# A change to a kernel

A Trainium2 kernel in raw Bass. Each change is traced through the code before it is run; then its result is given, and at the end why.

## The inputs

The reference program's inputs, by name, type and shape:

~~~text
x: float32 [16, 112, 256]
ctx_1024: float32 [16, 375, 256]
mask_BxSxS2_ik0: int32 [16, 112, 375]
L0_attn_w_qkv: float32 [256, 768]
L0_attn_w_out: float32 [256, 256]
L0_attn_pos_bias: float32 [44, 16]
L0_attn_scale_embed: float32 [44, 16]
L0_attn_if_gain: float32 [16]
L0_xattn_wq: float32 [256, 1024]
L0_xattn_wk: float32 [256, 1024]
L0_xattn_wv: float32 [256, 1024]
L0_xattn_wo: float32 [1024, 256]
L0_xattn_bo: float32 [256]
L0_xattn_w1: float32 [256, 1024]
L0_xattn_b1: float32 [1024]
L0_xattn_w2: float32 [1024, 256]
L0_xattn_b2: float32 [256]
L0_xattn_ln1_g: float32 [256]
L0_xattn_ln1_b: float32 [256]
L0_xattn_ln2_g: float32 [256]
L0_xattn_ln2_b: float32 [256]
L0_ffn_W_up: float32 [64, 1024]
L0_ffn_A_up: float32 [64, 64, 32]
L0_ffn_B_up: float32 [64, 64, 32]
L0_ffn_scale_up: float32 [1]
L0_ffn_bias_up: float32 [4096]
L0_ffn_W_down: float32 [64, 4096]
L0_ffn_A_down: float32 [64, 32, 64]
L0_ffn_B_down: float32 [64, 32, 64]
L0_ffn_scale_down: float32 [1]
L0_ffn_bias_down: float32 [1024]
L1_attn_A: float32 [128, 128]
L1_attn_B_w: float32 [128, 256]
L1_attn_B_b: float32 [128]
L1_attn_C_w: float32 [256, 128]
L1_attn_C_b: float32 [256]
L1_attn_D_w: float32 [256, 256]
L1_attn_D_b: float32 [256]
L1_attn_s_w1: float32 [128, 256]
L1_attn_s_b1: float32 [128]
L1_attn_s_w2: float32 [128, 128]
L1_attn_s_b2: float32 [128]
L1_attn_g_w: float32 [256, 256]
L1_attn_g_b: float32 [256]
L1_xattn_Wq: float32 [256, 256]
L1_xattn_Wk: float32 [256, 256]
L1_xattn_Wv: float32 [256, 256]
L1_ffn_Wg: float32 [16, 256]
L1_ffn_We_gate: float32 [16, 128, 256]
L1_ffn_We_up: float32 [16, 128, 256]
L1_ffn_We_down: float32 [16, 256, 128]
L1_ffn_Ws_gate: float32 [512, 256]
L1_ffn_Ws_up: float32 [512, 256]
L1_ffn_Ws_down: float32 [256, 512]
L1_ffn_Wsg: float32 [1, 256]
L2_attn_Wl: float32 [256, 256]
L2_attn_Wr: float32 [256, 256]
L2_attn_att_l: float32 [1, 32]
L2_attn_att_r: float32 [1, 32]
L2_attn_Wf: float32 [256, 256]
L2_attn_ln_gamma: float32 [256]
L2_attn_ln_beta: float32 [256]
L2_xattn_Wq: float32 [256, 256]
L2_xattn_bq: float32 [256]
L2_xattn_Wk: float32 [256, 256]
L2_xattn_bk: float32 [256]
L2_xattn_Wv: float32 [256, 256]
L2_xattn_bv: float32 [256]
L2_xattn_qn_scale: float32 [256]
L2_xattn_qn_bias: float32 [256]
L2_xattn_kn_scale: float32 [256]
L2_xattn_kn_bias: float32 [256]
L2_xattn_vn_scale: float32 [256]
L2_xattn_vn_bias: float32 [256]
L2_xattn_Wo: float32 [256, 256]
L2_xattn_bo: float32 [256]
L2_ffn_router_w: float32 [8, 256]
L2_ffn_router_b: float32 [8]
L2_ffn_w1: float32 [8, 2048, 256]
L2_ffn_b1: float32 [8, 2048]
L2_ffn_w2: float32 [8, 256, 1024]
L2_ffn_b2: float32 [8, 256]
L3_attn_ln1_g: float32 [256]
L3_attn_ln1_b: float32 [256]
L3_attn_ln2_g: float32 [256]
L3_attn_ln2_b: float32 [256]
L3_attn_ca_sub_w: float32 [2, 768, 256]
L3_attn_ca_Wl_w: float32 [1, 2]
L3_attn_ca_W_w: float32 [768, 256]
L3_attn_ca_B_w: float32 [768, 256]
L3_attn_ca_sub_b: float32 [2, 768]
L3_attn_ca_Wl_b: float32 [1, 2]
L3_attn_ca_W_b: float32 [768]
L3_attn_ca_B_b: float32 [768]
L3_attn_cp_sub_w: float32 [2, 256, 256]
L3_attn_cp_Wl_w: float32 [1, 2]
L3_attn_cp_W_w: float32 [256, 256]
L3_attn_cp_B_w: float32 [256, 256]
L3_attn_cp_sub_b: float32 [2, 256]
L3_attn_cp_Wl_b: float32 [1, 2]
L3_attn_cp_W_b: float32 [256]
L3_attn_cp_B_b: float32 [256]
L3_attn_cf_sub_w: float32 [2, 1024, 256]
L3_attn_cf_Wl_w: float32 [1, 2]
L3_attn_cf_W_w: float32 [1024, 256]
L3_attn_cf_B_w: float32 [1024, 256]
L3_attn_cf_sub_b: float32 [2, 1024]
L3_attn_cf_Wl_b: float32 [1, 2]
L3_attn_cf_W_b: float32 [1024]
L3_attn_cf_B_b: float32 [1024]
L3_attn_cm_sub_w: float32 [2, 256, 1024]
L3_attn_cm_Wl_w: float32 [1, 2]
L3_attn_cm_W_w: float32 [256, 1024]
L3_attn_cm_B_w: float32 [256, 1024]
L3_attn_cm_sub_b: float32 [2, 256]
L3_attn_cm_Wl_b: float32 [1, 2]
L3_attn_cm_W_b: float32 [256]
L3_attn_cm_B_b: float32 [256]
L3_xattn_Wq: float32 [256, 256]
L3_xattn_bq: float32 [256]
L3_xattn_Wk: float32 [256, 256]
L3_xattn_bk: float32 [256]
L3_xattn_Wv: float32 [256, 256]
L3_xattn_bv: float32 [256]
L3_xattn_Wo: float32 [256, 256]
L3_xattn_bo: float32 [256]
L3_ffn_W_fc: float32 [1024, 256]
L3_ffn_ln_w: float32 [1024]
L3_ffn_ln_b: float32 [1024]
L3_ffn_W_proj: float32 [256, 1024]
~~~

## The kernel

This version passes the check below. Parts that the changes do not touch are left out, as marked.

~~~python
from contextlib import ExitStack
import concourse.bass as bass
from concourse import mybir
from concourse.alu_op_type import AluOpType as ALU
F32 = mybir.dt.float32
I32 = mybir.dt.int32
U32 = mybir.dt.uint32
ACT = mybir.ActivationFunctionType
AX = mybir.AxisListType
NB, T, D = 16, 112, 256
S = 375
ST, SP_ = 3, 125
U = 4
NCH = NB // U
N4 = U * T
KD = D // 128
DMA = 16
class Progress:
    def __init__(self, core, name, *steps):
        self.sem = core.semaphore(name)
# ... lines 21 to 26 left out
    def step(self, step, u=0):
        at, count = self.offset[step]
        assert u < count and self.raised % self.per == at + u, (step, u, self.raised)
        self.raised += 1
        return self.sem
    def at(self, c, step, u=0):
        at, count = self.offset[step]
        assert u < count
        return c * self.per + (at + u + 1)
# ... lines 36 to 41 left out
        sb = lambda name, shape, dt=F32: stack.enter_context(nc.sbuf_tensor(name, shape, dt))
        self.x = sb("x", [T, NB, D])
        self.y = sb("y", [128, NB, D])
        self.ident = sb("ident", [128, 128])
        self.stats = sb("stats", [T, NB, 6])
        self.mean = sb("mean", [T, NB])
# ... lines 48 to 50 left out
        self.ones = sb("ones", [128, 128])
        self.mhalf = sb("mhalf", [128, 16])
        self.arena = [sb(f"arena{i}", [128, ARENA]) for i in range(2)]
        self.ps = stack.enter_context(nc.psum_tensor("ps", [128, 8, 512], F32))
        self.context = self.y[0:SP_, NB - 6:NB, :]
        self.constants = stack.enter_context(nc.semaphore("constants"))
    def semaphore(self, name):
        s = self.stack.enter_context(self.nc.semaphore(f"{self.stage}_{name}"))
        self.open.append(s.num)
        return s
# ... lines 61 to 64 left out
    def stand(self, eng):
        eng.sem_inc(self.passed[eng], 1)
ARENA = 13412
EPS = 1e-5
class Arena:
    def __init__(self, core, i):
        self.t, self.at, self.loads = core.arena[i], 0, []
# ... lines 72 to 96 left out
def norm_vector(core, dve, norm, first=U, stop=NB):
# ... lines 98 to 110 left out
def norm_pool(core, norm, first=U, stop=NB):
# ... lines 112 to 117 left out
def twice_vector(core, dve, norm, twice, first=U, stop=NB):
# ... lines 119 to 124 left out
def twice_pool(core, twice, first=U, stop=NB):
# ... lines 126 to 137 left out
def transposes(core, ps, src, rows_, parts):
    for k in range(parts):
        ins = core.nc.tensor.transpose(ps[:, k * rows_:(k + 1) * rows_], src[:, k * 128:(k + 1) * 128],
                                       core.ident[0:rows_, 0:rows_])
    return ins
class Norm:
    STEPS = ("st", "ag", ("eps", 1))
    def __init__(self, core, run, name, rows_=T, eps=EPS, parts=1, units=U):
        self.core, self.rows, self.eps, self.parts, self.units = core, rows_, eps, parts, units
        self.st = run.sbuf(name + "_st", [rows_, units, 6 * parts])
        self.mv = run.sbuf(name + "_mv", [rows_, units, 2])
        self.ve = run.sbuf(name + "_ve", [rows_, units])
        self.rs = run.sbuf(name + "_rs", [rows_, units])
        self.tag = name
    def steps(self, unit_count=None):
        n = self.units
        return ((self.tag + "st", n * self.parts), (self.tag + "ag", n), (self.tag + "eps", 1))
    def vector(self, dve, ve, c, src, ready):
        nc = self.core.nc
        for u in range(self.units):
            ready(u)
            for q in range(self.parts):
                nc.vector.bn_stats(self.st[:, u, 6 * q:6 * q + 6], src(u, q)).then_inc(ve.step(self.tag + "st", u * self.parts + q), 1)
        for u in range(self.units):
            dve.wait_ge(ve.sem, ve.at(c, self.tag + "st", u * self.parts + self.parts - 1))
            self.core.stand(dve)
            nc.vector.bn_aggr(self.mv[:, u, :], self.st[:, u, :]).then_inc(ve.step(self.tag + "ag", u), 1)
        dve.wait_ge(ve.sem, ve.at(c, self.tag + "ag", self.units - 1))
        nc.vector.tensor_scalar(self.ve[:, :], self.mv[:, :, 1], self.eps, None, ALU.add).then_inc(ve.step(self.tag + "eps"), 1)
    def pool(self, pool, ve, po, c):
        pool.wait_ge(ve.sem, ve.at(c, self.tag + "eps"))
        self.core.nc.gpsimd.tensor_tensor(self.rs[:, :], self.ve[:, :], self.core.mhalf[0:self.rows, 0:self.units],
                                                  ALU.pow).then_inc(po.step(self.tag + "rs"), 1)
    def apply(self, out, src, u):
        return self.core.nc.vector.tensor_scalar(out, src, self.mv[:, u, 0:1], self.rs[:, u:u + 1],
                                                 ALU.subtract, ALU.mult)
class L0Banded:
    name = "L0_attn"
    H = 16
    HD = D // H
    HK = H // KD
# ... lines 179 to 191 left out
        self.bias = a.load(every(d[n + "bias"], T), T, self.J * self.H)
# ... lines 193 to 195 left out
        self.scale = a.take(128, self.LEFT + 128 * self.J)
# ... lines 197 to 199 left out
        nc, ps, H, HD, HK, J, NEAR, PAD, GD, NG = core.nc, core.ps, self.H, self.HD, self.HK, self.J, self.NEAR, self.PAD, self.GD, self.NG
        sb, q, following = run.sbuf, self.q, run.following
        NI, RING, CG = J * KD, 8, 4
        xn, xT = sb("xn", [T, U, D]), sb("xT", [128, KD, N4])
# ... lines 204 to 217 left out
        norm, lead, seen = core.semaphore("norm"), core.semaphore("lead"), core.semaphore("seen")
# ... lines 219 to 222 left out
        written = [core.semaphore(f"written{u}") for u in range(U)]
# ... lines 224 to 226 left out
        pe_g, pe_a, pe_o, pe_w = one("tensor", "turned", NG), one("tensor", "aT", 4 * U), one("tensor", "oT", U), one("tensor", "out", U)
        ac_x, ac_q, ac_v, ac_e = one("scalar", "xT", KD), one("scalar", "qk", 2 * KD), one("scalar", "v", U), one("scalar", "exp", U)
        ac_g, ac_a, ac_o = one("scalar", "scores", NG), one("scalar", "aT", 4 * U), one("scalar", "oT", U)
        ve_x, ve_i, ve_g = one("vector", "xn", U), one("vector", "prod", NI), one("vector", "biased", NG)
# ... lines 231 to 296 left out
            pool.wait_ge(ve_x.sem, ve_x.at(0, "xn", U - 1))
# ... lines 298 to 354 left out
                dve.wait_ge(pe_g.sem, pe_g.at(c, "turned", g))
# ... lines 356 to 418 left out
                            dve.wait_ge(pe_x.sem, pe_x.at(c, "xT", KD - 1))
# ... lines 420 to 425 left out
            def turned(c):
                for b in range(KD):
                    act.wait_ge(pe_x.sem, pe_x.at(c, "xT", b))
                    nc.scalar.copy(xT[:, b], ps[:, 6 + b, 0:N4]).then_inc(ac_x.step("xT", b), 1)
# ... lines 430 to 484 left out
            def turn(c):
                for b in range(KD):
                    for u in range(U):
                        if b == 0:
                            ten.wait_ge(ve_x.sem, ve_x.at(c, "xn", u))
                        ins = nc.tensor.transpose(ps[:, 6 + b, u * T:(u + 1) * T], xn[:, u, b * 128:(b + 1) * 128], core.ident[0:T, 0:T])
                    ins.then_inc(pe_x.step("xT", b), 1)
            def qk(c, m):
                if m < KD:
                    ten.wait_ge(ac_x.sem, ac_x.at(c, "xT", KD - 1))
# ... lines 495 to 600 left out
    H, E = 16, 64
    I = H * E
    W = 2
# ... lines 604 to 615 left out
        nc, d, ps, H, E, I, W = core.nc, core.dram, core.ps, self.H, self.E, self.I, self.W
        sb, g = run.sbuf, self.g
# ... lines 618 to 622 left out
        h, hT = sb("h", [T, W, D]), sb("hT", [128, W, KD * T])
        unit = sb("unit", [SP_, N, I])
        sq = sb("sq", [SP_, I])
# ... lines 626 to 628 left out
        norm, zeroed = core.semaphore("norm"), core.semaphore("zeroed")
# ... lines 630 to 633 left out
        ac = Progress(core, "scalar", ("cT0", KD), ("hT", W), ("cT1", KD), ("sq", N), ("qT", W * 2), ("g0", KD), ("g1a", 1), ("kv0", 1),
                      ("g1b", 1), ("oT0", 2), ("kv1", 1), ("oT1", 2))
        ve = Progress(core, "vector", ("xn", W), *lnx.steps(), ("h", W))
# ... lines 637 to 640 left out
        po, po_n, po_r = Progress(core, "pool", ("lnxrs", 1)), Progress(core, "pool_context", ("lncrs", 1)), Progress(core, "pool_root", ("root", N))
# ... lines 642 to 679 left out
                    nc.gpsimd.tensor_tensor(y, y, self.bo, ALU.add).then_inc(po_y.step("bias", u), 1)
# ... lines 681 to 696 left out
                    dve.wait_ge(ve.sem, ve.at(c, "xn", u))
# ... lines 698 to 729 left out
                    dve.wait_ge(ac.sem, ac.at(c, "sq", i))
# ... lines 731 to 739 left out
                    dve.wait_ge(po_y.sem, po_y.at(c, "bias", u))
# ... lines 741 to 760 left out
                    act.wait_ge(pe.sem, pe.at(c, "hT", u))
# ... lines 762 to 896 left out
        self.sem = core.semaphore(name)
        self.count = {n: k + 1 for k, n in enumerate(numbers)}
        self.raised = 0
    def step(self, n):
        self.raised += 1
        assert self.count[n] == self.raised, (n, self.raised)
        return self.sem
    def at(self, n):
        return self.count[n]
# ... lines 906 to 910 left out
    I, F = 32, 64
# ... lines 912 to 922 left out
        n, E, I, F = self.name + "_", self.E, self.I, self.F
# ... lines 924 to 933 left out
        self.up, self.dn = (a.load(d[n + k], 128, E * I) for k in ("up", "down"))
# ... lines 935 to 937 left out
        nc, d, ps, sb = core.nc, core.dram, core.ps, run.sbuf
        G, E, K, I, F, P, R, CG, C, CHUNKS, RING = self.G, self.E, self.K, self.I, self.F, self.P, self.R, self.CG, self.C, self.CHUNKS, self.RING
# ... lines 940 to 943 left out
        xn = flat[0:T, 0:U * D].rearrange("p (u d) -> p u d", u=U)
        xT = flat[:, U * D:U * D + KD * N4].rearrange("p (k n) -> p k n", k=KD)
        rest = run.ahead[1]
        table = rest.take(128, CG, F)
        spread = rest.take(P, K, K * C, E)
# ... lines 949 to 954 left out
        first, count = {}, 0
# ... lines 956 to 959 left out
        norm, lead, folded, rows_out = (core.semaphore(n) for n in ("norm", "lead", "folded", "rows_out"))
# ... lines 961 to 963 left out
        ve = Progress(core, "vector", "xn", "kept")
        pe, ac = Progress(core, "tensor", ("xT", KD), ("lg", 1)), Progress(core, "scalar", ("xT", KD), ("lg", 1))
        pe_t, ve_t = Turns(core, "tensor_turn", range(count)), Turns(core, "vector_turn", range(count))
        ac_t = Turns(core, "scalar_turn", by_scalar)
# ... lines 968 to 1020 left out
                dve.wait_ge(pe.sem, pe.at(c - 1, "xT", KD - 1))
# ... lines 1022 to 1031 left out
                dve.wait_ge(ve_r.sem, ve_r.at(i, "which", C - 1))
                nc.vector.tensor_copy(at[:, :, :].rearrange("p k n -> p n k"), which[:, :, 0:K]).then_inc(ve_r.step("at"), 1)
# ... lines 1034 to 1048 left out
            def turned(name, i):
                n = first[name]
                dve.wait_ge(pe_t.sem, pe_t.at(n))
                nc.vector.tensor_copy(hots[i % 2][:, 0, :], ps[:, even(n), 0:4 * CG]).then_inc(ve_t.step(n), 1)
# ... lines 1053 to 1162 left out
            def turned(name, i):
                n = first[name]
                act.wait_ge(pe_t.sem, pe_t.at(n))
                nc.scalar.copy(hots[i % 2][:, 1, :], ps[:, even(n) + 1, 0:4 * CG]).then_inc(ac_t.step(n), 1)
# ... lines 1167 to 1446 left out
            def keep_turned(c):
                for k in range(KD):
                    act.wait_ge(pe_t.sem, pe_t.at(c, "yT", k))
                    nc.scalar.activation(yT[:, k], ps[:, k, 0:N4], ACT.Identity, bias=self.shift[:, k:k + 1],
                                                 scale=self.gain[:, k:k + 1]).then_inc(ac.step("yT", k), 1)
            def bend(c, first):
                for i in range(HK):
                    act.wait_ge(pe_u.sem, pe_u.at(c, "up", i))
                    if i == 0 and not first:
                        act.wait_ge(pe_o.sem, pe_o.at(c - 1, "out", U - 1))
                        core.stand(act)
                    nc.scalar.activation(hT[:, i], ps[:, i % 4, 0:N4], self.act, bias=self.b1[:, i:i + 1]).then_inc(ac_h.step("act", i), 1)
# ... lines 1459 to 1466 left out
            def turn(c, first):
                for k in range(KD):
                    if not first:
                        ten.wait_ge(ac_h.sem, ac_h.at(c - 1, "act", 4 + k))
                        core.stand(ten)
                    for u in range(U):
                        if k == 0:
                            ten.wait_ge(ve_n.sem, ve_n.at(c, "yn", u))
                        ins = nc.tensor.transpose(ps[:, k, u * T:(u + 1) * T], yn[:, u, k * 128:(k + 1) * 128],
                                                  core.ident[0:T, 0:T])
                    ins.then_inc(pe_t.step("yT", k), 1)
            def widen(c):
                for i in range(HK):
                    if i >= 4:
                        ten.wait_ge(ac_h.sem, ac_h.at(c, "act", i - 4))
                    for k in range(KD):
                        if i == 0:
                            ten.wait_ge(ac.sem, ac.at(c, "yT", 1 if k else 0))
                        ins = nc.tensor.matmul(ps[:, i % 4, 0:N4], self.w1[:, k, i * 128:(i + 1) * 128], yT[:, k],
                                               start=(k == 0), stop=(k == KD - 1))
                    ins.then_inc(pe_u.step("up", i), 1)
            def narrow(c, first):
                for u in range(U):
                    if not first:
                        ten.wait_ge(ve.sem, ve.at(c - 1, "out", u))
                        core.stand(ten)
                    for i in range(HK):
                        if u == 0:
                            ten.wait_ge(ac_h.sem, ac_h.at(c, "act", i))
                        nc.tensor.matmul(ps[0:T, 4 + u, 0:D], hT[:, i, u * T:(u + 1) * T], self.w2[:, i, :],
                                         start=(i == 0), stop=False)
                    nc.tensor.matmul(ps[0:T, 4 + u, 0:D], core.ones[0:1, 0:T], self.b2, start=False, stop=True).then_inc(pe_o.step("out", u), 1)
# ... lines 1499 to 1520 left out
class L1State:
# ... lines 1522 to 1541 left out
    def build(self, core, run):
# ... lines 1543 to 1549 left out
        grown, added = core.semaphore("grown"), core.semaphore("added")
# ... lines 1551 to 1681 left out
class L1Cross:
# ... lines 1683 to 1688 left out
    def build(self, core, run):
# ... lines 1690 to 1697 left out
        norm, lead, wqk_ready = core.semaphore("norm"), core.semaphore("lead"), core.semaphore("wqk")
# ... lines 1699 to 1791 left out
            def turned(n):
                if n >= 2:
                    act.wait_ge(pe_q.sem, pe_q.at(n - 2, "qT"))
                act.wait_ge(pe_x.sem, pe_x.at(n, "xT"))
                nc.scalar.copy(xT[:, n % 2], ps[:, XT, 0:KD * T]).then_inc(ac_x.step("xT"), 1)
# ... lines 1797 to 1831 left out
            def turn(n):
                ten.wait_ge(ve_x.sem, ve_x.at(n, "xn"))
                if n >= 1:
                    ten.wait_ge(ac_x.sem, ac_x.at(n - 1, "xT"))
                transposes(core, ps[:, XT], xn[:, n % 2], T, KD).then_inc(pe_x.step("xT"), 1)
# ... lines 1837 to 1902 left out
class Experts:
    K = 2
    TS = 128
# ... lines 1906 to 1920 left out
    def build(self, core, run):
        self.next_begin(core, run)
        nc, d, ps, E, K, TS, HM, NT, R = core.nc, core.dram, core.ps, self.E, self.K, self.TS, self.HM, self.NT, self.R
        WU, WD, XR, HR, YR, LAG = self.WU, self.WD, self.XR, self.HR, self.YR, self.LAG
# ... lines 1925 to 1940 left out
        J = -(-NB * T // TS)
# ... lines 1942 to 1949 left out
        norm, lead, marked, written = (core.semaphore(n) for n in ("norm", "lead", "marked", "written"))
# ... lines 1951 to 2128 left out
            def turned(i):
                dve.wait_ge(pe_t.sem, pe_t.at(i, "xsT"))
                nc.vector.tensor_copy(xsT[:, i % 2].rearrange("p k s -> p (k s)"), ps[:, i % 2, 0:KD * TS]).then_inc(ve_t.step("xsT"), 1)
# ... lines 2132 to 2298 left out
            def turn(i):
                if i >= 2:
                    ten.wait_ge(ve_t.sem, ve_t.at(i - 2, "xsT"))
                ten.wait_ge(gathered[i % XR], DMA * (i // XR + 1))
                for k in range(KD):
                    ins = nc.tensor.transpose(ps[:, i % 2, k * TS:(k + 1) * TS], xs_at(i)[:, k * 128:(k + 1) * 128], core.ident[:, :])
                ins.then_inc(pe_t.step("xsT"), 1)
# ... lines 2306 to 2345 left out
class L1Experts(Experts):
    name = "L1_ffn"
    E, HM = 16, 1
    R = E + 1
    NT = tiles_for_any(E, Experts.TS)
    WU, WD, XR, XS, HR, YR, LAG = 8, 8, 22, 16, 4, 8, 2
# ... lines 2352 to 2378 left out
    def down(self, w, m):
        return self.packed[:, w, self.UP:self.UP + D]
# ... lines 2381 to 2429 left out
class L2Experts(Experts):
    name = "L2_ffn"
    E, HM = 8, 1024 // 128
    R = E
    NT = tiles_for_any(E, Experts.TS)
    WU, WD, XR, XS, HR, YR, LAG = 2, 2, 4, 0, 2, 4, 1
# ... lines 2436 to 2448 left out
    def pack(np, a):
        part = lambda m: m.swapaxes(-1, -2).reshape(m.shape[0], -1, 128, m.shape[1]).swapaxes(1, 2).reshape(m.shape[0], 128, -1)
        up = np.concatenate([part(a.pop("L2_ffn_w1")), a.pop("L2_ffn_b1").reshape(8, -1, 128).swapaxes(1, 2)], axis=2)
        down = np.concatenate([part(a.pop("L2_ffn_w2")), np.broadcast_to(a.pop("L2_ffn_b2")[:, None, :], (8, 128, D))], axis=2)
# ... lines 2453 to 2459 left out
    def up(self, w, k, m):
        return self.ups[:, w, k * 2048 + m * 128:k * 2048 + (m + 1) * 128]
    def down(self, w, m):
        return self.downs[:, w, m * D:(m + 1) * D]
# ... lines 2464 to 2507 left out
class L2Graph:
    name = "L2_attn"
    H = 8
    HD = D // H
# ... lines 2512 to 2520 left out
    def build(self, core, run):
# ... lines 2522 to 2531 left out
        norm, lead = core.semaphore("norm"), core.semaphore("lead")
        ln = Norm(core, run, "ln", units=2)
        per = lambda eng, n, c=1: Progress(core, eng + "_" + n, (n, c))
        pe_x, pe_f, pe_m, pe_s, pe_d = per("tensor", "xT"), per("tensor", "f"), per("tensor", "maxT"), per("tensor", "spread"), per("tensor", "den")
        pe_n, pe_c, pe_o = per("tensor", "num"), per("tensor", "ctxT"), per("tensor", "out")
        ac_n, ac_x, ac_r, ac_w, ac_c = per("scalar", "xn"), per("scalar", "xT"), Progress(core, "scalar_f", ("hundredth", 1), ("fr", 1)), per("scalar", "exp"), per("scalar", "ctxT")
        ve_x, ve_n = per("vector", "xn"), per("vector", "nmr")
        ve_s = Progress(core, "vector_score", ("leaky", 1), ("prod", 1), ("sum", 1))
        ve_t = Progress(core, "vector_top", ("top", 1), ("diag", 1))
# ... lines 2541 to 2543 left out
        ve_y, ve_a = Progress(core, "vector_y", *ln.steps()), Progress(core, "vector_add", ("gain", 2), ("out", 2), ("stats", 2))
        po, po_b = Progress(core, "pool", ("lnrs", 1)), per("pool", "shift")
# ... lines 2546 to 2681 left out
            def turned(n):
                act.wait_ge(pe_x.sem, pe_x.at(n, "xT"))
                nc.scalar.copy(xT[:, n], ps[:, XT, 0:KD * T]).then_inc(ac_x.step("xT"), 1)
# ... lines 2685 to 2712 left out
        def _(ten):
            def turn(n):
                if n < U:
                    ten.wait_ge(ve_x.sem, ve_x.at(n, "xn"))
                else:
                    ten.wait_ge(ac_n.sem, ac_n.at(n - U, "xn"))
                if n >= 1:
                    ten.wait_ge(ac_x.sem, ac_x.at(n - 1, "xT"))
                transposes(core, ps[:, XT], core.y[0:T, n, :], T, KD).then_inc(pe_x.step("xT"), 1)
# ... lines 2722 to 2735 left out
            def spread(f):
# ... lines 2737 to 2790 left out
class L2Cross:
    name = "L2_xattn"
    H = 16
    HD = D // H
# ... lines 2795 to 2799 left out
    RAW = 6
# ... lines 2801 to 2814 left out
    def build(self, core, run):
# ... lines 2816 to 2821 left out
        raw = sb("raw", [SP_, RAW, 2 * D])
# ... lines 2823 to 2834 left out
        norm, lead, zeroed, gains, bias = (core.semaphore(n) for n in ("norm", "lead", "zeroed", "gains", "bias"))
# ... lines 2836 to 2838 left out
        pe_s, pe_m, pe_t, pe_p = per("tensor", "scores"), per("tensor", "maxT"), per("tensor", "turned"), per("tensor", "pv")
        pe_r, pe_w, pe_o, pe_b = per("tensor", "den"), per("tensor", "spread"), per("tensor", "out"), per("tensor", "bias")
        ve_x, ve_off, ve_qT, ve_kT = per("vector", "xn", 3), per("vector", "off_x"), per("vector", "q"), per("vector", "kT", NQ // 2)
# ... lines 2842 to 2844 left out
        ve_r, ve_d, ve_o = per("vector", "inverse"), per("vector", "divided"), Progress(core, "vector_out", ("out", 1), ("stats", 1))
# ... lines 2846 to 2848 left out
        po_b, po_q, po_k = per("pool", "bias", ST), *(Progress(core, "pool_" + w, ("neg", 1), ("root", 1), ("off", 1)) for w in "qk")
        po_d, ve_t, po_e = per("pool", "drop"), per("vector", "keep"), per("pool", "kept", 2)
# ... lines 2851 to 3088 left out
        def _(act):
# ... lines 3090 to 3117 left out
            def turned(n, bank):
                act.wait_ge(pe_x.sem, pe_x.at(n, "xT"))
                nc.scalar.copy(xT[:, n % 2], ps[:, bank, 0:KD * T]).then_inc(ac_x.step("xT"), 1)
# ... lines 3121 to 3126 left out
            def keys_turned(n, j, bank):
                act.wait_ge(pe_kT.sem, pe_kT.at(n, "kT", j))
                nc.scalar.activation(kT[:, n % 2, j * S:(j + 1) * S], ps[:, bank, 0:S], ACT.Identity, bias=self.shift_k[:, j:j + 1],
                                     scale=self.gain_k[:, j:j + 1]).then_inc(ac_kT.step("kT", j // 2), 1)
# ... lines 3131 to 3193 left out
        def _(ten):
            def turn(n, bank):
                if n < 3:
                    ten.wait_ge(ve_x.sem, ve_x.at(0, "xn", n))
                else:
                    ten.wait_ge(ac_f.sem, ac_f.at(n - 3, "xn"))
                transposes(core, ps[:, bank], xn[:, n % 2], T, KD).then_inc(pe_x.step("xT"), 1)
# ... lines 3201 to 3260 left out
            def spread(n, bank):
# ... lines 3262 to 3374 left out
class L3Cross:
    name = "L3_xattn"
    H = 16
    HD = D // H
# ... lines 3379 to 3393 left out
    def build(self, core, run):
# ... lines 3395 to 3410 left out
        norm, lead, zeroed, bias = core.semaphore("norm"), core.semaphore("lead"), core.semaphore("zeroed"), core.semaphore("bias")
# ... lines 3412 to 3415 left out
        pe_s, pe_m, pe_t, pe_p = per("tensor", "scores"), per("tensor", "maxT"), per("tensor", "turned"), per("tensor", "pv")
        pe_w, pe_o, pe_b = per("tensor", "spread"), per("tensor", "out"), per("tensor", "bias")
        ve_x, ve_q, ve_k = per("vector", "xn"), per("vector", "q"), per("vector", "k1")
        ve_m, ve_s = per("vector", "max", 3), per("vector", "shifted")
        ve_r, ve_d, ve_o = per("vector", "inverse"), per("vector", "divided"), Progress(core, "vector_out", ("out", 1), ("stats", 1))
        ac_x, ac_k, ac_v = per("scalar", "xT"), per("scalar", "k0"), per("scalar", "v", 2)
        ac_e, ac_p, po_b = per("scalar", "exp", 2), per("scalar", "o"), per("pool", "x")
# ... lines 3423 to 3606 left out
            def turned(n, bank):
                act.wait_ge(pe_x.sem, pe_x.at(n, "xT"))
                if n >= 2:
                    act.wait_ge(pe_q.sem, pe_q.at(n - 2, "q"))
                nc.scalar.copy(xT[:, n % 2], ps[:, bank, 0:KD * T]).then_inc(ac_x.step("xT"), 1)
# ... lines 3612 to 3669 left out
        def _(ten):
            def turn(n, bank):
                ten.wait_ge(ve_x.sem, ve_x.at(n, "xn"))
                transposes(core, ps[:, bank], xn[:, n % 2], T, KD).then_inc(pe_x.step("xT"), 1)
# ... lines 3674 to 3725 left out
            def spread(n, bank):
# ... lines 3727 to 3817 left out
class Ahead:
# ... lines 3819 to 3821 left out
    def scale(self, dve, k):
# ... lines 3823 to 3828 left out
    def bend(self, act, k):
        i = self.items[k]
        act.wait_ge(self.mixed, self.n + k + 1)
        self.core.nc.scalar.activation(i.s0, i.s0, ACT.Tanh).then_inc(self.bent, 1)
# ... lines 3833 to 3840 left out
    def added(self, dve, k):
        dve.wait_ge(self.mixed, 3 * self.n + k + 1)
# ... lines 3843 to 3848 left out
class L3Self:
    name = "L3_attn"
    H = 16
    HD = D // H
# ... lines 3853 to 3876 left out
    def build(self, core, run):
# ... lines 3878 to 3893 left out
        pe_s, pe_t, pe_p = per("tensor", "scores"), per("tensor", "turned", 2), per("tensor", "pv")
        pe_r, pe_w, pe_o = per("tensor", "den"), per("tensor", "spread"), per("tensor", "out")
        ve_x, ve_q, ve_m, ve_s = per("vector", "h"), per("vector", "q"), per("vector", "max", 2), per("vector", "sub", 2)
        ve_r, ve_d, ve_y, ve_o = per("vector", "inverse"), per("vector", "divided"), per("vector", "y"), per("vector", "out")
        ac_x, ac_k, ac_v, ac_s = per("scalar", "xT"), per("scalar", "k"), per("scalar", "v"), per("scalar", "scores", 2)
# ... lines 3899 to 3933 left out
        def _(dve):
# ... lines 3935 to 3944 left out
            def queries(n):
                dve.wait_ge(pe_q.sem, pe_q.at(n, "q"))
                split = lambda t: t.rearrange("p (j t) -> p j t", j=NQ)
                nc.vector.scalar_tensor_tensor(out=split(q[:, n % 2]), in0=split(ps[:, 1, 0:NQ * T]), scalar=HD ** -0.5,
                                               in1=bq.unsqueeze(2).to_broadcast([128, NQ, T]), op0=ALU.mult, op1=ALU.add).then_inc(ve_q.step("q"), 1)
            def shifted(n, f):
# ... lines 3951 to 3954 left out
                nc.vector.tensor_tensor(t, t, m.unsqueeze(2).to_broadcast([T, H // 2, T]), ALU.subtract).then_inc(ve_s.step("sub", f), 1)
# ... lines 3956 to 3960 left out
            def divided(n):
                dve.wait_ge(pe_w.sem, pe_w.at(n, "spread"))
                if n >= 2:
                    dve.wait_ge(pe_o.sem, pe_o.at(n - 2, "out"))
                dve.wait_ge(ac_p.sem, ac_p.at(n, "o"))
                nc.vector.tensor_tensor(on[:, n % 2], o[:, n % 3], ps[:, 7, 0:NQ * T], ALU.mult).then_inc(ve_d.step("divided"), 1)
            def update(n, bank):
                dve.wait_ge(pe_o.sem, pe_o.at(n, "out"))
                dve.wait_ge(ve_y.sem, ve_y.at(n, "y"))
                y = core.y[0:T, n, :]
                nc.vector.tensor_tensor(y, y, ps[0:T, bank, 0:D], ALU.add).then_inc(ve_o.step("out"), 1)
# ... lines 3972 to 4038 left out
        def _(act):
            def turned(n):
                for b in range(KD):
                    act.wait_ge(pe_x.sem, pe_x.at(n, "xT"))
                    ins = nc.scalar.activation(xT[:, n % 2, b * T:(b + 1) * T], ps[:, 7 if n == 1 else 6, b * T:(b + 1) * T], ACT.Identity,
                                               bias=self.shift[:, b:b + 1], scale=self.gain[:, b:b + 1])
                ins.then_inc(ac_x.step("xT"), 1)
# ... lines 4046 to 4055 left out
            def scores(n):
                if n >= 2:
                    act.wait_ge(pe_t.sem, pe_t.at(n - 2, "turned", 1))
                act.wait_ge(pe_s.sem, pe_s.at(n, "scores"))
                for f in range(2):
                    nc.scalar.copy(by_bank(half(p, n, f)), ps[0:T, 2 * f:2 * f + 2, 0:HT]).then_inc(ac_s.step("scores", f), 1)
# ... lines 4062 to 4072 left out
            def widened(n):
                act.wait_ge(ve_r.sem, ve_r.at(n, "inverse"))
                if n >= 1:
                    act.wait_ge(pe_w.sem, pe_w.at(n - 1, "spread"))
                nc.scalar.copy(heads(wide[:, :]), inverse[:, n % 2].unsqueeze(2).to_broadcast([T, H, Z])).then_inc(ac_r.step("wide"), 1)
# ... lines 4078 to 4103 left out
        def _(ten):
            def turn(n, bank):
                ten.wait_ge(ve_x.sem, ve_x.at(n, "h"))
                transposes(core, ps[:, bank], h[:, n % 2], T, KD).then_inc(pe_x.step("xT"), 1)
# ... lines 4108 to 4117 left out
            def scores(n):
# ... lines 4119 to 4124 left out
                ins.then_inc(pe_s.step("scores"), 1)
            def turned(n, f):
                ten.wait_ge(ve_s.sem, ve_s.at(n, "sub", f))
                for g in range(2):
                    for j in range(NQ):
                        at = j * T
                        ins = nc.tensor.transpose(ps[0:T, 4 + 2 * f + g, at:at + T], half(p, n, f)[:, g * HT + at:g * HT + at + T], core.ident[0:T, 0:T])
                ins.then_inc(pe_t.step("turned", f), 1)
# ... lines 4133 to 4141 left out
            def denominators(n):
                ten.wait_ge(ac_p.sem, ac_p.at(n, "o"))
                for j in range(NQ):
                    ins = nc.tensor.matmul(ps[0:T, 3, j * HQ:(j + 1) * HQ], o[:, n % 3, j * T:(j + 1) * T], core.ident[:, 0:128:Z], start=True, stop=True)
                ins.then_inc(pe_r.step("den"), 1)
            def spread(n):
                ten.wait_ge(ac_r.sem, ac_r.at(n, "wide"))
                for j in range(NQ):
                    ins = nc.tensor.transpose(ps[:, 7, j * T:(j + 1) * T], wide[:, j * 128:(j + 1) * 128], core.ident[0:T, 0:T])
                ins.then_inc(pe_w.step("spread"), 1)
            def project(n, bank):
# ... lines 4153 to 4155 left out
                ins.then_inc(pe_o.step("out"), 1)
# ... lines 4157 to 4161 left out
            turn(0, 6)
# ... lines 4163 to 4165 left out
            turn(1, 7)
            values(0)
            scores(0)
            turn(2, 6)
            ten.wait_ge(ac_s.sem, ac_s.at(0, "scores", 0))
            queries(1)
            ten.wait_ge(ac_s.sem, ac_s.at(0, "scores", 1))
# ... lines 4173 to 4178 left out
            for i in range(NB):
                if i + 1 < NB:
# ... lines 4181 to 4184 left out
                    if i >= 3:
                        ten.wait_ge(ve_o.sem, ve_o.at(i - 3, "out"))
# ... lines 4187 to 4197 left out
                if i + 1 < NB:
                    ten.wait_ge(ac_s.sem, ac_s.at(i + 1, "scores", 0))
                if i >= 2:
                    if i + 1 == NB:
                        ten.wait_ge(ve_o.sem, ve_o.at(i - 3, "out"))
                    project(i - 2, 0)
                if i + 1 < NB:
                    ten.wait_ge(ac_s.sem, ac_s.at(i + 1, "scores", 1))
# ... lines 4206 to 4215 left out
                if i + 3 < NB:
                    turn(i + 3, 6)
                if i >= 1:
                    spread(i - 1)
            ten.wait_ge(ve_r.sem, ve_r.at(NB - 2, "inverse"))
            denominators(NB - 1)
            ten.wait_ge(ve_o.sem, ve_o.at(NB - 3, "out"))
            project(NB - 2, 0)
            spread(NB - 1)
# ... lines 4225 to 4228 left out
class L3Mlp(Mlp):
    name = "L3_mlp"
    act = ACT.Gelu_apprx_tanh
    def weights(self, a, d):
        n = "L3_attn_"
        def flat(src, parts, k):
# ... lines 4235 to 4237 left out
            v = a.take(parts, cols)
# ... lines 4239 to 4244 left out
        self.cm = generated(lambda s: flat(rows(s), 128, self.HK), d, n + "cm", lambda s: s, True, mix["cm", "w"], later)
# ... lines 4246 to 4248 left out
        self.bf = generated(lambda s: flat(s, 128, 0), col_d_named(col_d, n + "cf"), n + "cf", lambda s: s, False, mix["cf", "b"])
        self.bm = generated(row, d, n + "cm", lambda s: s, False, mix["cm", "b"][0:1, :])
        self.items = [self.cf, self.cm, self.bf, self.bm]
        self.gain, self.shift = (a.load(d[n + "ln2_" + k + "_c"], 128, KD) for k in "gb")
    def prepare(self, core, run):
        self.w1 = self.cf.s0.rearrange("p (k n) -> p k n", k=KD)
        self.w2 = self.cm.s0.rearrange("p (k n) -> p k n", k=self.HK)
        self.b1, self.b2 = self.bf.s0, self.bm.s0
class L3Feed:
    name = "L3_ffn"
    H = 1024
    HK = H // 128
    SIZE = D * H
    def weights(self, a, d):
        self.fc = a.load(rows(d["L3_ffn_W_fcT"]), 128, KD, self.H)
        self.pr = a.load(rows(d["L3_ffn_W_projT"]), 128, self.HK, D)
        self.lw = a.load(d["L3_ffn_ln_w_c"], 128, self.HK)
        self.lb = a.load(d["L3_ffn_ln_b_c"], 128, self.HK)
        self.mats = [m.rearrange("p k n -> p (k n)") for m in (self.fc, self.pr)]
# ... lines 4268 to 4403 stand in the diff
        self.arrived, self.loads = own[0], DMA * len(own[1].loads)
    def sbuf(self, name, shape, dt=F32):
        return self.stack.enter_context(self.core.nc.sbuf_tensor(f"{self.core.stage}_{name}", shape, dt))
    def prefetch(self, eng):
        if self.ahead:
            sem, arena = self.ahead
            for dst, src in arena.loads:
                eng.dma_start(dst, src).then_inc(sem, DMA)
    def ahead_arrived(self, eng):
        sem, arena = self.ahead
        eng.wait_ge(sem, DMA * len(arena.loads))
STAGES = [L0Banded, L0Cross, L0Mlp, L0Kron, L1State, L1Cross, L1Experts, L2Graph, L2Cross, L2Experts, L3Self, L3Mlp, L3Cross, L3Feed]
def runs(numbers):
    out = []
    for n in sorted(numbers):
        if out and out[-1][1] == n:
            out[-1][1] = n + 1
        else:
            out.append([n, n + 1])
    return out
def program(nc, d, out, stages):
    with ExitStack() as stack:
# ... lines 4426 to 4429 left out
        for i, s in enumerate(stages):
# ... lines 4431 to 4436 left out
        first = core.semaphore("ident")
        core.x_in, lead = x_in, core.semaphore("lead")
        with nc.Block() as block:
            @block.sync
            def _(sp):
# ... lines 4442 to 4444 left out
                sp.dma_start(core.ident[:, :], d["ident"]).then_inc(first, DMA)
# ... lines 4446 to 4451 left out
            def _(pool):
                nc.gpsimd.memset(core.mhalf[:, :], -0.5).then_inc(core.constants, 1)
                nc.gpsimd.memset(core.ones[:, :], 1.0).then_inc(core.constants, 1)
# ... lines 4455 to 4457 left out
                core.stand(pool)
# ... lines 4459 to 4466 left out
        for i, s in enumerate(stages):
# ... lines 4468 to 4483 left out
        written = core.semaphore("written")
        with nc.Block() as block:
            @block.sync
            def _(sp):
                sp.dma_start(out.rearrange("b t c -> t b c"), core.x[:, :, :]).then_inc(written, DMA)
                sp.wait_ge(written, DMA)
def layout(inputs):
# ... lines 4491 to 4496 left out
    a["ident"] = np.eye(128, dtype=np.float32)
    a["L1_attn_AT"] = i["L1_attn_A"].T
    a["heads"] = np.kron(np.eye(8), np.ones((16, 1))).astype(np.float32)
# ... lines 4500 to 4504 left out
    a["L0_attn_scales"] = np.tile(scales[list(L0Banded.ROWS)].T, (L0Banded.HK, 1))
# ... lines 4506 to 4509 left out
    a["before"] = np.triu(np.ones((128, 128), np.float32), 1)
    a["upto"] = np.triu(np.ones((128, 128), np.float32))
    a["L1_ffn_router"] = np.concatenate([a.pop("L1_ffn_Wg"), a.pop("L1_ffn_Wsg")])
    turn = lambda v: np.swapaxes(v, -1, -2)
    for k in ("up", "down"):
# ... lines 4515 to 4565 left out
~~~

## The check

Each version is built for the chip and then run in the instruction-level simulator with its race detector on. The run must end, and the outputs must be finite and agree with the reference within bounds. A version can fail by a data race, a semaphore race, a deadlock, NaN or inf, wrong values, a read of memory that it has not written, or a refusal by the build. The simulator fills memory that was never written with NaN and refuses most reads of bytes that still belong to an earlier tile.

## Change 1, to the kernel above

~~~diff
--- before.py
+++ after.py
@@ -4268,136 +4268,178 @@
     def build(self, core, run):
         nc, ps, H, HK = core.nc, core.ps, self.H, self.HK
         sb = run.sbuf
-        xn, xT = sb("xn", [T, U, D]), sb("xT", [128, U, KD * T])
-        h, hT = sb("h", [T, U, H]), sb("hT", [128, U, HK * T])
-        norm, written = core.semaphore("norm"), core.semaphore("written")
-        W = U // 2
-        lns = [Norm(core, run, f"ln{i}", parts=2, units=W) for i in range(2)]
-        pe = Progress(core, "tensor", "xT", ("up", 2 * U), ("hT", 2 * U), "out")
-        ac = Progress(core, "scalar", "xT", ("gelu", 2 * U), "hT")
-        ve_t = Progress(core, "vector_hT", "hT")
-        ve_x, ve_o = Progress(core, "vector_xn", "xn"), Progress(core, "vector_out", "out")
-        ve = Progress(core, "vector", *(x for i in range(2) for x in (*lns[i].steps(), (f"hn{i}", W))))
-        po = Progress(core, "pool", ("ln0rs", 1), ("ln1rs", 1))
+        xn, xT, hT, sq = sb("xn", [T, U, D]), sb("xT", [128, KD, N4]), sb("hT", [128, HK, N4]), sb("sq", [128, HK, N4])
+        centred, line, bias = sb("centred", [128, HK, D + 1]), sb("line", [64, D]), sb("bias", [T, D])
+        mean, square, var, rs = (sb(t, [T, U]) for t in ("mean", "square", "var", "rs"))
+        norm, written, made = core.semaphore("norm"), core.semaphore("written"), core.semaphore("made")
+        sums, lines, spread = core.semaphore("sums"), core.semaphore("lines"), core.semaphore("spread")
+        pe_t, pe_u = Progress(core, "tensor_xT", ("xT", KD)), Progress(core, "tensor_up", ("up", HK))
+        pe_s, pe_o = Progress(core, "tensor_squares", ("squares", 1)), Progress(core, "tensor_out", "out")
+        ac_t, ac_g, ac_s = Progress(core, "scalar_xT", ("xT", KD)), Progress(core, "scalar_gelu", ("gelu", HK)), Progress(core, "scalar_square", ("square", HK))
+        ve_x, ve_a, ve_o = Progress(core, "vector_xn", "xn"), Progress(core, "vector_added", ("added", HK - 1)), Progress(core, "vector_out", "out")
+        ve_v = Progress(core, "vector_var", *(x for p in range(2) for x in ((f"mean{p}", 1), (f"raw{p}", 1), (f"square{p}", 1), (f"diff{p}", 1), (f"var{p}", 1))))
+        po_r, po_b = Progress(core, "pool_rs", ("rs", 2)), Progress(core, "pool_bias", "x")
         block = run.block
         @block.sync
         def _(sp):
             with sp.Fori(0, NCH) as c:
-                sp.wait_ge(ve_o.sem, ve_o.at(c, "out", U - 1))
-                core.stand(sp)
-                sp.dma_start(core.out[:, bass.ds(U * c, U), :], core.x[0:T, bass.ds(U * c, U), :]).then_inc(written, DMA)
-            sp.wait_ge(written, DMA * NCH)
+                for p in range(2):
+                    sp.wait_ge(ve_o.sem, ve_o.at(c, "out", 2 * p + 1))
+                    core.stand(sp)
+                    sp.dma_start(core.out[:, bass.ds(U * c + 2 * p, 2), :], core.x[0:T, bass.ds(U * c + 2 * p, 2), :]).then_inc(written, DMA)
+            sp.wait_ge(written, DMA * 2 * NCH)
         @block.gpsimd
         def _(pool):
+            nc.gpsimd.memset(centred[:, :, D:D + 1], 1.0).then_inc(made, 1)
             norm_pool(core, norm)
+            pool.wait_ge(made, 2)
             with pool.Fori(0, NCH) as c:
-                for ln in lns:
-                    ln.pool(pool, ve, po, c)
+                for u in range(U):
+                    x = core.x[0:T, U * c + u, :]
+                    pool.wait_ge(ve_x.sem, ve_x.at(c, "xn", u))
+                    core.stand(pool)
+                    nc.gpsimd.tensor_tensor(x, x, bias[:, :], ALU.add).then_inc(po_b.step("x", u), 1)
+                for p in range(2):
+                    two = slice(2 * p, 2 * p + 2)
+                    pool.wait_ge(ve_v.sem, ve_v.at(c, f"var{p}"))
+                    nc.gpsimd.tensor_tensor(rs[:, two], var[:, two], core.mhalf[0:T, 0:2], ALU.pow).then_inc(po_r.step("rs", p), 1)
         @block.vector
         def _(dve):
             def normalise(c, first):
                 if not first:
-                    dve.wait_ge(pe.sem, pe.at(c - 1, "xT", U - 1))
+                    dve.wait_ge(pe_t.sem, pe_t.at(c - 1, "xT", KD - 1))
                     core.stand(dve)
                 for u in range(U):
                     normed(core, xn[:, u], U * c + u).then_inc(ve_x.step("xn", u), 1)
-            def turned(c, u):
-                dve.wait_ge(pe.sem, pe.at(c, "hT", 2 * u + 1))
-                for i in range(HK // 2, HK):
-                    ins = nc.vector.tensor_scalar(hT[:, u, i * T:(i + 1) * T], ps[:, 4 + (2 * u + 1) % 4, (i - HK // 2) * T:(i - HK // 2 + 1) * T],
-                                                  self.lw[:, i:i + 1], self.lb[:, i:i + 1], ALU.mult, ALU.add)
-                ins.then_inc(ve_t.step("hT", u), 1)
-            def hidden_norms(c):
-                for i, ln in enumerate(lns):
-                    ln.vector(dve, ve, c, lambda u, q: h[:, W * i + u, q * 512:(q + 1) * 512],
-                              lambda u: dve.wait_ge(ac.sem, ac.at(c, "gelu", 2 * (W * i + u) + 1)))
-                    if i:
-                        for u in range(W):
-                            turned(c, u)
-                    dve.wait_ge(po.sem, po.at(c, f"ln{i}rs"))
-                    for u in range(W):
-                        ln.apply(h[:, W * i + u], h[:, W * i + u], u).then_inc(ve.step(f"hn{i}", u), 1)
-                for u in range(W, U):
-                    turned(c, u)
+            def added(c):
+                for i in range(1, HK):
+                    dve.wait_ge(ac_s.sem, ac_s.at(c, "square", i))
+                    if i > 1:
+                        dve.wait_ge(ve_a.sem, ve_a.at(c, "added", i - 2))
+                    nc.vector.tensor_tensor(sq[:, 0], sq[:, 0], sq[:, i], ALU.add).then_inc(ve_a.step("added", i - 1), 1)
             def outputs(c):
-                for u in range(U):
-                    dve.wait_ge(pe.sem, pe.at(c, "out", u))
+                for p in range(2):
+                    two, banks = slice(2 * p, 2 * p + 2), slice(4 + 2 * p, 6 + 2 * p)
+                    dve.wait_ge(pe_s.sem, pe_s.at(c, "squares"))
+                    dve.wait_ge(pe_o.sem, pe_o.at(c, "out", 2 * p + 1))
                     core.stand(dve)
-                    x = core.x[0:T, U * c + u, :]
-                    nc.vector.tensor_tensor(x, x, ps[0:T, u, 0:D], ALU.add).then_inc(ve_o.step("out", u), 1)
+                    nc.vector.tensor_scalar(mean[:, two].unsqueeze(2), ps[0:T, banks, D:D + 1], 1.0 / H, None, ALU.mult).then_inc(ve_v.step(f"mean{p}"), 1)
+                    nc.vector.tensor_scalar(var[:, two].unsqueeze(2), ps[0:T, banks, D + 1:D + 2], 1.0 / H, EPS, ALU.mult, ALU.add).then_inc(ve_v.step(f"raw{p}"), 1)
+                    dve.wait_ge(ve_v.sem, ve_v.at(c, f"mean{p}"))
+                    nc.vector.tensor_tensor(square[:, two], mean[:, two], mean[:, two], ALU.mult).then_inc(ve_v.step(f"square{p}"), 1)
+                    dve.wait_ge(ve_v.sem, ve_v.at(c, f"square{p}"))
+                    nc.vector.tensor_tensor(var[:, two], var[:, two], square[:, two], ALU.subtract).then_inc(ve_v.step(f"diff{p}"), 1)
+                    dve.wait_ge(ve_v.sem, ve_v.at(c, f"diff{p}"))
+                    nc.vector.tensor_scalar(var[:, two], var[:, two], EPS, None, ALU.max).then_inc(ve_v.step(f"var{p}"), 1)
+                    dve.wait_ge(po_b.sem, po_b.at(c, "x", U - 1))
+                    dve.wait_ge(po_r.sem, po_r.at(c, "rs", p))
+                    core.stand(dve)
+                    for u in range(2 * p, 2 * p + 2):
+                        x = core.x[0:T, U * c + u, :]
+                        nc.vector.scalar_tensor_tensor(out=x, in0=ps[0:T, 4 + u, 0:D], scalar=rs[:, u:u + 1], in1=x,
+                                                       op0=ALU.mult, op1=ALU.add).then_inc(ve_o.step("out", u), 1)
             normalise(0, True)
             norm_vector(core, dve, norm)
             dve.wait_ge(run.arrived, run.loads)
+            dve.wait_ge(spread, 1)
+            for i in range(HK):
+                nc.vector.scalar_tensor_tensor(out=centred[:, i, 0:D], in0=self.pr[:, i, :], scalar=self.lw[:, i:i + 1], in1=ps[:, 6, 0:D],
+                                               op0=ALU.mult, op1=ALU.subtract).then_inc(made, 1)
+                if i == 0:
+                    dve.wait_ge(spread, 2)
+                    nc.vector.tensor_copy(bias[:, :], ps[0:T, 7, 0:D]).then_inc(made, 1)
             normed_rest(core, dve, norm)
             with dve.Fori(0, NCH - 1) as c:
-                hidden_norms(c)
                 normalise(c + 1, False)
+                added(c)
                 outputs(c)
-            hidden_norms(NCH - 1)
+            added(NCH - 1)
             outputs(NCH - 1)
         @block.scalar
         def _(act):
             act.wait_ge(run.arrived, run.loads)
-            with act.Fori(0, NCH) as c:
-                for u in range(U):
-                    act.wait_ge(pe.sem, pe.at(c, "xT", u))
-                    nc.scalar.copy(xT[:, u], ps[:, u, 0:KD * T]).then_inc(ac.step("xT", u), 1)
-                for u in range(U):
-                    for q in range(2):
-                        act.wait_ge(pe.sem, pe.at(c, "up", 2 * u + q))
-                        nc.scalar.activation(h[:, u, q * 512:(q + 1) * 512], ps[0:T, 4 + (2 * u + q) % 4, :], ACT.Gelu).then_inc(ac.step("gelu", 2 * u + q), 1)
-                for u in range(U):
-                    act.wait_ge(pe.sem, pe.at(c, "hT", 2 * u))
-                    for i in range(HK // 2):
-                        ins = nc.scalar.activation(hT[:, u, i * T:(i + 1) * T], ps[:, 4 + 2 * u % 4, i * T:(i + 1) * T], ACT.Identity,
-                                                   bias=self.lb[:, i:i + 1], scale=self.lw[:, i:i + 1])
-                    ins.then_inc(ac.step("hT", u), 1)
+            def keep_turned(c):
+                for k in range(KD):
+                    act.wait_ge(pe_t.sem, pe_t.at(c, "xT", k))
+                    nc.scalar.copy(xT[:, k], ps[:, k, 0:N4]).then_inc(ac_t.step("xT", k), 1)
+            def bend(c, first):
+                for i in range(HK):
+                    act.wait_ge(pe_u.sem, pe_u.at(c, "up", i))
+                    if i == 0 and not first:
+                        act.wait_ge(pe_o.sem, pe_o.at(c - 1, "out", U - 1))
+                        act.wait_ge(pe_s.sem, pe_s.at(c - 1, "squares"))
+                        core.stand(act)
+                    nc.scalar.activation(hT[:, i], ps[:, i % 4, 0:N4], ACT.Gelu).then_inc(ac_g.step("gelu", i), 1)
+                    act.wait_ge(ac_g.sem, ac_g.at(c, "gelu", i))
+                    nc.scalar.activation(sq[:, i], hT[:, i], ACT.Square).then_inc(ac_s.step("square", i), 1)
+            act.wait_ge(sums, 1)
+            nc.scalar.activation(line[0:1, :], ps[0:1, 4, 0:D], ACT.Copy, scale=1.0 / H).then_inc(lines, 1)
+            nc.scalar.copy(line[32:33, :], ps[32:33, 4, 0:D]).then_inc(lines, 1)
+            keep_turned(0)
+            bend(0, True)
+            with act.Fori(1, NCH) as c:
+                keep_turned(c)
+                bend(c, False)
         @block.tensor
         def _(ten):
             ten.wait_ge(run.arrived, run.loads)
-            def feed(c, first):
+            def turn(c, first):
+                for k in range(KD):
+                    if not first:
+                        ten.wait_ge(ac_g.sem, ac_g.at(c - 1, "gelu", 4 + k))
+                        core.stand(ten)
+                    for u in range(U):
+                        if k == 0:
+                            ten.wait_ge(ve_x.sem, ve_x.at(c, "xn", u))
+                        ins = nc.tensor.transpose(ps[:, k, u * T:(u + 1) * T], xn[:, u, k * 128:(k + 1) * 128], core.ident[0:T, 0:T])
+                    ins.then_inc(pe_t.step("xT", k), 1)
+            def widen(c):
+                for i in range(HK):
+                    if i >= 4:
+                        ten.wait_ge(ac_g.sem, ac_g.at(c, "gelu", i - 4))
+                    for k in range(KD):
+                        if i == 0:
+                            ten.wait_ge(ac_t.sem, ac_t.at(c, "xT", 1 if k else 0))
+                        ins = nc.tensor.matmul(ps[:, i % 4, 0:N4], self.fc[:, k, i * 128:(i + 1) * 128], xT[:, k],
+                                               start=(k == 0), stop=(k == KD - 1))
+                    ins.then_inc(pe_u.step("up", i), 1)
+            def narrow(c, first):
                 for u in range(U):
-                    ten.wait_ge(ve_x.sem, ve_x.at(c, "xn", u))
                     if not first:
-                        core.stand(ten)
                         ten.wait_ge(ve_o.sem, ve_o.at(c - 1, "out", u))
                         core.stand(ten)
-                    transposes(core, ps[:, u], xn[:, u], T, KD).then_inc(pe.step("xT", u), 1)
-                for u in range(U):
-                    ten.wait_ge(ac.sem, ac.at(c, "xT", u))
-                    for q in range(2):
-                        if u >= 2:
-                            ten.wait_ge(ac.sem, ac.at(c, "gelu", 2 * u + q - 4))
-                        for k in range(KD):
-                            ins = nc.tensor.matmul(ps[0:T, 4 + (2 * u + q) % 4, :], xT[:, u, k * T:(k + 1) * T],
-                                                   self.fc[:, k, q * 512:(q + 1) * 512], start=(k == 0), stop=(k == KD - 1))
-                        ins.then_inc(pe.step("up", 2 * u + q), 1)
-                def turn(u):
-                    ten.wait_ge(ve.sem, ve.at(c, f"hn{u // W}", u % W))
-                    for q in range(2):
-                        if u < 2:
-                            ten.wait_ge(ac.sem, ac.at(c, "gelu", 2 * u + q + 4))
-                        elif q:
-                            ten.wait_ge(ve_t.sem, ve_t.at(c, "hT", u - 2))
-                        else:
-                            ten.wait_ge(ac.sem, ac.at(c, "hT", u - 2))
-                        transposes(core, ps[:, 4 + (2 * u + q) % 4], h[:, u, q * 512:(q + 1) * 512], T, HK // 2).then_inc(pe.step("hT", 2 * u + q), 1)
-                def down(u):
                     for i in range(HK):
-                        if i == 0:
-                            ten.wait_ge(ac.sem, ac.at(c, "hT", u))
-                        if i == HK // 2:
-                            ten.wait_ge(ve_t.sem, ve_t.at(c, "hT", u))
-                        ins = nc.tensor.matmul(ps[0:T, u, 0:D], hT[:, u, i * T:(i + 1) * T], self.pr[:, i, :],
-                                               start=(i == 0), stop=(i == HK - 1))
-                    return ins
-                for u in range(U):
-                    turn(u)
-                for u in range(U):
-                    down(u).then_inc(pe.step("out", u), 1)
-            feed(0, True)
-            with ten.Fori(1, NCH) as c:
-                feed(c, False)
+                        if u == 0:
+                            ten.wait_ge(ac_g.sem, ac_g.at(c, "gelu", i))
+                        ins = nc.tensor.matmul(ps[0:T, 4 + u, 0:D + 1], hT[:, i, u * T:(u + 1) * T], centred[:, i, :], start=(i == 0), stop=(i == HK - 1))
+                    ins.then_inc(pe_o.step("out", u), 1)
+                    if u == 0:
+                        if not first:
+                            ten.wait_ge(ve_o.sem, ve_o.at(c - 1, "out", U - 1))
+                        ten.wait_ge(ve_a.sem, ve_a.at(c, "added", HK - 2))
+                        core.stand(ten)
+                        for w in range(U):
+                            ins = nc.tensor.matmul(ps[0:T, 4 + w, D + 1:D + 2], sq[:, 0, w * T:(w + 1) * T], core.ones[:, 0:1], start=True, stop=True)
+                        ins.then_inc(pe_s.step("squares"), 1)
+            for i in range(HK):
+                nc.tensor.matmul(ps[0:1, 4, 0:D], self.lw[:, i:i + 1], self.pr[:, i, :], start=(i == 0), stop=(i == HK - 1))
+                ins = nc.tensor.matmul(ps[32:33, 4, 0:D], self.lb[:, i:i + 1], self.pr[:, i, :], start=(i == 0), stop=(i == HK - 1))
+            ins.then_inc(sums, 1)
+            turn(0, True)
+            ten.wait_ge(lines, 1)
+            nc.tensor.matmul(ps[:, 6, 0:D], core.ones[0:1, :], line[0:1, :], start=True, stop=True).then_inc(spread, 1)
+            ten.wait_ge(lines, 2)
+            nc.tensor.matmul(ps[0:T, 7, 0:D], core.ones[32:33, 0:T], line[32:33, :], start=True, stop=True).then_inc(spread, 1)
+            widen(0)
+            turn(1, False)
+            ten.wait_ge(made, 2 + HK)
+            narrow(0, True)
+            with ten.Fori(1, NCH - 1) as c:
+                widen(c)
+                turn(c + 1, False)
+                narrow(c, False)
+            widen(NCH - 1)
+            narrow(NCH - 1, False)
 class Run:
     def __init__(self, core, stack, block, own, ahead, following):
         self.core, self.stack, self.block, self.ahead, self.following = core, stack, block, ahead, following
~~~

### Trace

1. The hunks of the `L3Feed` diff, in order.
 - Allocations: `xT`, `hT` are re-laid as [128, k, 448]. New are `sq`, `centred` [128, 8, 257], `line` [64, 256], `bias` [112, 256] and `mean`, `square`, `var`, `rs`. `h` and the two `Norm` objects go.
 - Semaphores: new `made`, `sums`, `lines`, `spread` and one `Progress` per product.
 - sync: two stores per chunk, final wait `DMA * 2 * NCH`.
 - gpsimd: memset of `centred` column 256, a wait on `made`, a bias add into `core.x`, pow by pairs.
 - vector: `centred` and `bias` are made, then `added`, then `outputs` with variance steps on banks 4 to 7.
 - scalar: two reads of bank 4, `keep_turned`, `bend` with Gelu and Square.
 - tensor: sums in bank 4, spreads in banks 6 and 7, and `turn`, `widen`, `narrow`.

2. Space. Per partition the new buffers are xn 4096, xT 3584, hT 14336, sq 14336, centred 8224, line 1024, bias 1024, small 64: 46688 bytes. The two arenas take 107296, x and y 16384 each, and ident and ones 512 each, with small rest. The total is about 188 KB, well below the roughly 208 KiB that the Trainium skill (SBUF) calls usable. It closes.

3. Algebra. `centred[j] = lw_j*pr_j - (1/H)*sum(lw*pr)`, so hidden times `centred` gives the sum over (g - mean)*lw*pr. Column 256 is 1.0, giving the sum of g. `bias` is sum(lb*pr). `raw` is sum(g²)/H + EPS, minus mean², floored at EPS, then pow -0.5. Output: rs*ps + (x + bias). The values are right if the bytes are ready.

4. Preparatory sums. `ps[0:1, 4, 0:D]` and `ps[32:33, 4, 0:D]` are two groups open in bank 4 at once, each with `start=(i == 0)`. Does one clear the other? The Trainium skill (PSUM) gives the zero region as bank × written quadrants: quadrant 0 and quadrant 1 are separate. `sums` rises on the last matmul. Both scalar reads follow `act.wait_ge(sums, 1)`. The spreads use K=1 at partitions 0 and 32, into banks 6 and 7, so the different row tiles do not share a bank. `line[32:33]` is guarded by `lines` 2, which also frees bank 4 before `narrow`. It closes.

5. `made` increments. gpsimd: `memset(centred[:, :, D:D + 1], 1.0).then_inc(made, 1)`, one. Vector, i=0: `centred[:, 0]` raises one, then `dve.wait_ge(spread, 2)`, then `tensor_copy(bias...)` raises one. i=1..7 raises seven. Total 1 + 8 + 1 = 10. The tensor wait `2 + HK` = 10 is the total, so `centred` is whole and banks 6 and 7 are read out before `narrow(0)`.

6. The gpsimd wait is `pool.wait_ge(made, 2)`, followed by the loop whose first trip reads `bias[:, :]`. Which increments can make 2? Memset plus `centred[0]` gives 2 with the bias copy not issued: it comes after `centred[0]` on the vector queue and also waits for `spread` 2. If the memset is late, `centred[0]` plus the copy gives 2 as well. No printed vector wait puts `centred[0]` after the memset; `norm_vector` is left out. So the same value names different sets of events.

7. Does another gpsimd wait cover the bias copy? `ve_x.at(0, "xn", u)` is raised by `normalise(0, True)`, which precedes the whole setup on the vector engine. `norm_pool` stands before the `made` wait and serves statistics that `norm_vector` issues before `centred`. For u=0, c=0 nothing else is waited for. So the add of `bias` into `core.x[0:T, 0, :]` can run while or before the vector engine writes `bias`. A threshold of 3 would be the number of increments up to and including the copy. This is real: an ambiguous wait, and behind it an unordered read of `bias`.

8. Remaining vector and tensor loops. `turn(c+1)` waits for gelu 4+k of chunk c: up i=4+k was the last user of bank k (i % 4), so banks 0 and 1 are free. Vector issues `normalise(c + 1)` before `added(c)`, and tensor issues `turn(c+1)` before `narrow(c)`, so no cycle appears. `normalise(c+1)` waits for `xT` of chunk c, so `xn` is free.

9. `narrow`: after out u=0, squares go to column 257 of banks 4..7 with `start=True`. Then out u=1..3 start again in banks 5..7. This clears bits, not data, so column 257 stands; bank 4's out group is already finished. For later chunks the waits for `out` 0 and then `out` U-1 of c-1 cover all four banks' readers. `outputs` p=0 reads banks 4 and 5 after out 1, while the tensor engine is in banks 6 and 7. It closes.

10. `bend` overwrites `hT` and `sq` only after out 3 and squares of c-1. Squares follows `added` 6 of that chunk, so every vector read of `sq` is over. In `added(c)` each add waits for the one before (i-2 for i>1). The max of `square` waits covers all slots. Every new vector operation has at most one PSUM tensor input, and gpsimd touches only SBUF. The bias add reads x after `xn` u, and `outputs` waits for `po_b` 3 and `rs` p. The store waits for out 2p+1 and totals 8 × 16. It closes.

11. Ranking. The only fault found is `pool.wait_ge(made, 2)`. It is met in setup, before any chunk output. It has two faces: the wait that different increments of two engines can satisfy, and the resulting race on `bias`. The wait comes first in program order, and its ambiguity holds without looking at the data access, so a semaphore race is the likelier first report, with a data race on `bias` second and an unwritten read of it third.

Verdict before the run: it fails with a semaphore race (chance of passing: 5 in 100).

### Result

The version failed with a semaphore race.

~~~text
SemaphoreRace: Pool (I-36534) waits for semaphore $143 L3_ffn_made >= 2, which can be met by Pool (I-36529) (incremented it to 1), DVE (I-36613) (incremented it to 2) and also by DVE (I-36613) (incremented it to 2), DVE (I-36615) (incremented it to 3), DVE (I-36616) (incremented it to 4), DVE (I-36617) (incremented it to 5), DVE (I-36618) (incremented it to 6), DVE (I-36619) (incremented it to 7), DVE (I-36620) (incremented it to 8), DVE (I-36621) (incremented it to 9), DVE (I-36622) (incremented it to 10): on hardware the wait may pass after either.
~~~

## Trying a fix

Steps 6 and 7 found it: Pool I-36534 waits for `made` >= 2, met by memset I-36529 plus DVE I-36613, or by I-36613 plus I-36615. Step 7's threshold 3 stays ambiguous without the memset, so the bias copy needs its own semaphore, also awaited before `narrow`.

~~~diff
--- before.py
+++ after.py
@@ -4272,5 +4272,5 @@
         centred, line, bias = sb("centred", [128, HK, D + 1]), sb("line", [64, D]), sb("bias", [T, D])
         mean, square, var, rs = (sb(t, [T, U]) for t in ("mean", "square", "var", "rs"))
-        norm, written, made = core.semaphore("norm"), core.semaphore("written"), core.semaphore("made")
+        norm, written, made, biased = core.semaphore("norm"), core.semaphore("written"), core.semaphore("made"), core.semaphore("biased")
         sums, lines, spread = core.semaphore("sums"), core.semaphore("lines"), core.semaphore("spread")
         pe_t, pe_u = Progress(core, "tensor_xT", ("xT", KD)), Progress(core, "tensor_up", ("up", HK))
@@ -4293,5 +4293,5 @@
             nc.gpsimd.memset(centred[:, :, D:D + 1], 1.0).then_inc(made, 1)
             norm_pool(core, norm)
-            pool.wait_ge(made, 2)
+            pool.wait_ge(biased, 1)
             with pool.Fori(0, NCH) as c:
                 for u in range(U):
@@ -4348,5 +4348,5 @@
                 if i == 0:
                     dve.wait_ge(spread, 2)
-                    nc.vector.tensor_copy(bias[:, :], ps[0:T, 7, 0:D]).then_inc(made, 1)
+                    nc.vector.tensor_copy(bias[:, :], ps[0:T, 7, 0:D]).then_inc(biased, 1)
             normed_rest(core, dve, norm)
             with dve.Fori(0, NCH - 1) as c:
@@ -4433,5 +4433,6 @@
             widen(0)
             turn(1, False)
-            ten.wait_ge(made, 2 + HK)
+            ten.wait_ge(made, 1 + HK)
+            ten.wait_ge(biased, 1)
             narrow(0, True)
             with ten.Fori(1, NCH - 1) as c:
~~~

`biased` has one increment, the bias copy, so Pool's wait has one meaning and orders the read of `bias`. `made` now totals 1 + 8 = 9, which the tensor wait asks for in full, and `biased` frees bank 7. Pool reaches its wait after `norm_pool`, so no cycle appears. One more semaphore is a small risk; a fault hidden in the later loops, where some helpers are left out, weighs more. Chance of passing: 83 in 100.

The patched version passed the check.

The pass confirms that the renamed increment and the split waits close the race in the simulator; no run was made on a chip, and no hunk was tested alone. That no cycle appears rested on `norm_pool` and `norm_vector`, whose lines are left out; the pass supports it. A semaphore for the bias copy is one cure and not the only one: a separate semaphore for the memset would leave `made` to the vector engine alone, whose second increment is the copy. The patch cures the fault. It adds no order beyond what the change wanted: tensor still awaits the same ten events. No part of the change is given up.

## Why change 1 failed

The deciding rule: an increment that a wait did not count, and that could help meet the wait in place of one counted, is safe only when ordered after the wait or after the increments counted; nothing orders the memset and the vector increments so. Before the change, `L3Feed` had no `made`; its printed `Progress` objects were each raised by one engine.

A chip could be harmed too, depending on timing: with the memset counted, no printed wait keeps gpsimd from reading a stale `bias`.

The trace in hindsight. The verdict before the run was right, and steps 6 and 7 decided it. Step 7 is true where it says "A threshold of 3 would be the number of increments up to and including the copy". With the memset late, 3 is met by slot 0 of `centred`, the copy and slot 1, so 3 would cover the read of `bias`; different increments could still meet the wait. Step 6 noted that `norm_vector` is left out; the message confirms that it did not put the vector increments after the memset.

To carry over. When increments that are not ordered among themselves raise one semaphore and a wait asks for less than the total, list which sets of increments can reach that value. An increment that the wait did not count is safe if it is ordered after the wait or after the increments counted. If the sets differ, order the increments, wait for the total, or give the awaited write a semaphore of its own, and check that the wait then covers the write the waiter reads.
